# A change to a kernel

A Trainium2 kernel in raw Bass. Each change is traced through the code before it is run; then its result is given, and at the end why.

## The inputs

From the reference program:

~~~python
kernel_name = 'mk_gnn_resnorm_d2_gnn_r32_2c7373'
~~~

The reference program's inputs, by name, type and shape:

~~~text
x: float32 [3125, 256]
src: int32 [50000]
dst: int32 [50000]
edge_attr_3: float32 [50000, 3]
edge_weight: float32 [50000]
L0_gnn_Wn: float32 [3, 256, 256]
L0_gnn_bn: float32 [3, 256]
L0_gnn_Ws: float32 [3, 256, 256]
L0_gnn_bs: float32 [3, 256]
L1_gnn_W: float32 [256, 256]
L1_gnn_a_src: float32 [8, 32]
L1_gnn_a_dst: float32 [8, 32]
L1_gnn_edge_W: float32 [256, 3]
L1_gnn_edge_b: float32 [256]
L1_gnn_bias: float32 [256]
~~~

## The kernel

This version passes the check below. Parts that the changes do not touch are left out, as marked.

~~~python
from contextlib import ExitStack
import numpy as np
import concourse.bass as bass
from concourse import mybir
F32 = mybir.dt.float32
BF16 = mybir.dt.bfloat16
I32 = mybir.dt.int32
ALU = mybir.AluOpType
ACT = mybir.ActivationFunctionType
X = mybir.AxisListType.X
P = 128
SHIFT = 7
N = 3125
D = 256
E = 50000
HOPS = 3
HEADS = 8
HD = D // HEADS
EF = 3
U = 8
NW = 26
USED = (N + P - 1) // P
FULLW = N // P
EC = 392
LAST = E - (P - 1) * EC
PADN = USED * P
GROUPS = EC // U
REC = 8
HX = D + HEADS
HW = HD + 1
HR = HX + HEADS
FC = 32
BIG = 1.0e38
EPS = 1e-5
HI = 32
UP = 30
WEIGHED = 14
TURNED = 24
RUNG = 12
LOW = 512
CODE0 = 0x3000
LOW_BITS = 9
TAILW = 64
LOK = P
DST_BEAT = 1.05
PAD_STEP = 7
FINAL = [(0, 9, 9), (9, 18, 18), (18, USED, 21)]
NC = 416
NCD = NC + 16
NB = NC // 16
NQ = NC // 4
GC = 512
OWN_GROUPS = 4
OWN = 2 * OWN_GROUPS * GC
GW = GC // P
NG = (N + GC - 1) // GC
TAIL = N - (NG - 1) * GC
NT = USED * P
NA = 10
MIDWAY = 14
WBITS = 5
LOCAL = 9
SPLITS = 11
ROWS_STORED = 2 * (NG - 1)
BEATS = [n * USED + w + 1 for n in range(HOPS * NG) for w in range(USED) if n % NG < NG - 1 or w % 4 == 0]
WIDE = PADN * GC
TAIL0 = (NG - 1) * WIDE
SPARE0 = TAIL0 + PADN * TAILW + 4 * TAILW
CELLS = 10038528
FILLS = 18
FILL = CELLS // (P * FILLS)
FOUND = U * (U + 1) // 2 * P
FIRST = (U - 1) * P
assert GC == LOW and TAIL <= TAILW and SPARE0 + P * U <= CELLS and P * FILLS * FILL == CELLS and CELLS < 1 << 24
assert CODE0 + 2 * PADN < 0x7f00
assert GROUPS % 2 == 1 and PADN * (PADN + 1) + PADN < 1 << 24
assert (P - 1) * PAD_STEP + NCD <= N
assert USED <= 1 << WBITS and 4 * WBITS <= 24
assert 0 < LAST < EC and EC % U == 0
assert NC % 16 == 0 and NC % U == 0 and NC >= (E + USED * (P - 1)) // P
def build(nc, x, src, dst, edge_attr, edge_weight, Wn, bn, Ws, bs, W, a_src, a_dst, edge_W, edge_b, bias, out):
    with ExitStack() as ctx:
        def sb(name, shape, dt=F32, where=ctx):
            return where.enter_context(nc.sbuf_tensor(name, shape, dt))
        def sem(name):
            return ctx.enter_context(nc.semaphore(name))
        def dram(name, shape):
            return nc.dram_tensor(name, shape, F32, kind="Internal").ap()
        rows_dst = dram("rows_by_dst", [P * NCD, REC])
        adj = dram("adjacency", [CELLS, 1])
        hh_dram = dram("gat_rows", [NW * P, HR])
        he_dram = dram("gat_h_by_edge", [NQ, P, 4 * HX])
# ... lines 93 to 103 left out
        low_c = sb("low_c", [P, 1])
        wT = sb("wT", [P, 2 * HOPS, 2, D])
        w1T = sb("w1T", [P, 2, D + 2 * HEADS])
        bcol = sb("bcol", [P, HOPS, 2])
# ... lines 108 to 111 left out
        rec = sb("rec", [P, NCD, REC])
        digits = sb("digits", [P, OWN + 2 * NC])
        window_row = digits[0:1, OWN:OWN + 2 * NC].rearrange("p (r c) -> p r c", r=2)
        sort = ExitStack()
        pads = sb("pads", [P, NCD * REC], F32, sort)
# ... lines 117 to 122 left out
        hcur = sb("hcur", [P, USED, D])
        xT = hcur[:, :, :].rearrange("p w d -> p (w d)").rearrange("p (q n) -> p q n", q=2)
        acc = sb("acc", [P, NW, HX])
        work = ExitStack()
# ... lines 127 to 164 left out
        earlier = sb("earlier", [P, 2 * P], F32, work)
        ohlo = sb("ohlo", [P, 2, U, LOK], BF16, work)
        TERMS = 2 * P + LOK + 1
# ... lines 168 to 230 left out
        psum = ctx.enter_context(nc.psum_tensor("psum", [P, 8 * 512], F32))
        bank = [psum[:, 512 * i:512 * i + 512] for i in range(8)]
# ... lines 233 to 267 left out
        s_tab = sem("table_copied")
        s_look = sem("table_read")
        s_upd = sem("table_updated")
# ... lines 271 to 357 left out
        def nodes(t):
            return t.rearrange("(w p) d -> p w d", p=P)
        def window_word(engine, g, n=1):
            return nc.values_load_multi_w_load_instructions(
                quad_windows[0:1, bass.ds(g, n)], engines=(engine,), min_val=0, max_val=(1 << 4 * WBITS) - 1,
                skip_runtime_bounds_check_because="four counts of the USED windows, less one, of WBITS bits each")[1]
        def window_of(eng, word, j):
            return eng.compute_val((word >> WBITS * j) & (1 << WBITS) - 1).with_bounds(min_val=0, max_val=NW - 1)
        def windows(engine, g, n=1):
            eng = {mybir.EngineType.PE: nc.tensor, mybir.EngineType.DVE: nc.vector}[engine]
            return [window_of(eng, word, j) for word in window_word(engine, g, n) for j in range(4)]
        def split(eng, parts, full, sem_, q):
            for i in range(3):
                nc.vector.tensor_copy(parts[i], full).then_inc(sem_, 1)
                eng.wait_ge(sem_, q + 2 * i + 1)
                if i < 2:
                    nc.vector.tensor_tensor(full, full, parts[i], ALU.subtract).then_inc(sem_, 1)
                    eng.wait_ge(sem_, q + 2 * i + 2)
        def width(g):
            return GC if g < NG - 1 else TAIL
        def group_windows(g):
            return range(GW * g, min(GW * g + GW, USED))
        def tile_of(g, w):
            wide = GC if g < NG - 1 else TAILW
            at = g * WIDE + w * P * wide
            return adj[at:at + P * wide, :].rearrange("(p c) o -> p (c o)", p=P)[:, 0:width(g)]
        quads = [(b, min(4, NB - b)) for b in range(0, NB, 4)]
        def pair_rows(p):
            return psum[:, (4 + 2 * p) * 512:(6 + 2 * p) * 512]
        def pair_totals(p):
            return bank[3][:, 0:3 * U]
        def found_at(j):
            return sum(U - i for i in range(j)) * P
        def own_term(g, b):
            return digits[:, (2 * g + b) * GC:(2 * g + b + 1) * GC]
        G_BANK = (0, 4, 4)
        def clear(eng, i, s_done):
            eng.dma_start(adj[i * P * FILL:(i + 1) * P * FILL, :].rearrange("(p c) o -> p (c o)", p=P),
                          zeros[:, :]).then_inc(s_done, 16)
        ahead_x = [(w, min(2, USED - w)) for w in range(0, USED, 2)]
        def pairs_of(t):
            return t.rearrange("p (a b) -> p a b", b=2)
        block = ctx.enter_context(nc.Block())
        @block.sync
        def _(sp):
            most, whole = P - 16, P - 1
            sp.wait_ge(s_blank, 2)
            for t, v, s_done in ((dst_i, dst, s_ends_in), (src_i, src, s_ends_in), (w_in, edge_weight, s_in)):
                rows = v[0:whole * EC].rearrange("(p c) -> p c", c=EC)
                if t is w_in:
                    sp.wait_ge(s_blank, 5)
                sp.dma_start(t[0:most, :], rows[0:most, :]).then_inc(s_done, 16)
                sp.dma_start(t[most:whole, :], rows[most:whole, :]).then_inc(s_done, 16)
# ... lines 411 to 436 left out
            for m in range(1, 2 * HOPS + 1):
                sp.wait_ge(s_wT_pe, m)
                mat = W if m == 2 * HOPS else (Wn, Ws)[m % 2][m // 2]
                sp.dma_start(wraw[:, :, :], mat.rearrange("(a p) k -> p a k", p=P)).then_inc(s_w, 16)
            sp.wait_ge(s_split, 5)
            sp.wait_ge(s_ones, 1)
            for j in range(4):
# ... lines 444 to 447 left out
                for b in range(3):
                    r0 = FC * j + 27 + b
                    sp.dma_start(ew_j[r0:r0 + 1, j, :], ew_parts[EF:EF + 1, b, :]).then_inc(s_small, 16)
            sp.wait_ge(s_adj, 16 * (EC - GROUPS))
            sp.wait_ge(s_adj_last, 16 * GROUPS)
            sp.wait_ge(s_place, GROUPS)
            sp.wait_ge(s_upd, U // 2 * GROUPS)
            sp.wait_ge(s_tab, U // 2 * GROUPS + 1)
            def store_rows(w0, w1):
                sp.wait_ge(s_kept, min(w1, USED))
                rows = nodes(hh_dram)[:, w0:w1, :]
                sp.dma_start(rows[:, :, 0:HX], x0[:, w0:w1, :]).then_inc(s_hst, 16)
                sp.dma_start(rows[:, :, HX:HR], s_src[:, w0:w1, :]).then_inc(s_hst, 16)
# ... lines 461 to 478 left out
            def load_kept(g):
                sp.dma_start(gath[:, g % 4, :, 0:HX],
                             he_dram[g, :, :].rearrange("p (c d) -> p c d", c=4)).then_inc(s_ld[g % 4], 16)
# ... lines 482 to 503 left out
            for w0, w1, split_at in FINAL:
                for a, b, s_done in ((w0, split_at, s_fin), (split_at, w1, s_fin_v)):
# ... lines 506 to 509 left out
                    else:
                        on_vector += b - a
                    sp.wait_ge(s_done, on_act if s_done is s_fin else on_vector)
                    full = min(b, FULLW)
                    sp.dma_start(nodes(out[a * P:full * P, :]), hcur[:, a:full, :]).then_inc(s_out, 16)
# ... lines 515 to 518 left out
        def _(pool):
# ... lines 520 to 543 left out
            for t in range(GROUPS):
                for c in range(t * U, t * U + U):
# ... lines 546 to 552 left out
                    pool.indirect_dma_start(
                        out=adj, in_=total[:, c:c + 1],
                        out_offset=bass.IndirectOffsetOnAxis(ap=place[:, 0, c:c + 1], axis=0),
                        in_offset=None, compute_op=ALU.add if t else ALU.bypass).then_inc(s_adj_last if c % U == U - 1 else s_adj, 16)
            pool.wait_ge(s_place, GROUPS)
            pool.wait_ge(s_fill, 2 + 16)
            pool.wait_ge(s_rec, 6)
# ... lines 560 to 582 left out
            def scale_rows(b, first):
                for q in range(4):
                    g = 4 * b + q
                    pool.wait_ge(s_ld[q], 16 * (b + 1))
                    if not first:
                        pool.wait_ge(s_mm, 4 * (g - 3))
                    nc.gpsimd.tensor_tensor(
                        val[:, q, :, 0:D].rearrange("p c (h d) -> p c h d", h=HEADS),
                        gath[:, q, :, 0:HX].rearrange("p c (h d) -> p c h d", d=HW)[:, :, :, 0:HD],
                        s_sb[:, bass.ds(4 * g, 4), :].unsqueeze(3).broadcast_to([P, 4, HEADS, HD]),
                        ALU.mult).then_inc(s_val, 1)
# ... lines 594 to 602 left out
        def flat(t):
            return t.rearrange("p a b -> p (a b)")
        @block.tensor
        def _(pe):
            def g_multiply(k, w):
                n = k * USED + w
                if n >= 2:
                    pe.wait_ge(s_G, n - 1)
                h = xT if k == 0 else ht
                for b in range(2):
                    i = pe.matmul(bank[G_BANK[k] + n % 2][:, 0:D], h[:, b, w * P:(w + 1) * P], wT[:, 2 * k, b, :], start=b == 0,
                                  stop=b == 1)
                i.then_inc(s_gm, 1)
# ... lines 616 to 631 left out
                    i.then_inc(s_wT_pe, 1)
                    yield
                pe.wait_ge(s_x, 32)
                pe.wait_ge(s_wT, 2 * HOPS + 3)
                for k, (w, n) in enumerate(ahead_x):
                    if k >= 2:
                        pe.wait_ge(s_xT, k - 1)
                    for a in range(n):
                        for b in range(2):
                            i = pe.transpose(bank[k % 2][:, b * D + a * P:b * D + (a + 1) * P],
                                             x_in[:, w + a, b * P:(b + 1) * P], identf[:, :])
                    i.then_inc(s_xt, 1)
                    yield
                pe.wait_ge(s_xT, len(ahead_x))
                for w in range(USED):
                    g_multiply(0, w)
                    yield
            def own_product(m):
                g, b = divmod(m, 2)
                for a in range(2):
                    i = pe.matmul(bank[m % 2][:, :], wT[:, 1, a, b * P:(b + 1) * P], xT[:, a, g * GC:(g + 1) * GC],
                                  start=a == 0, stop=a == 1)
                i.then_inc(s_xt, 1)
            def key_rows(t, p, cold):
                if not cold:
                    pe.wait_ge(s_dup, U * t - U)
                pe.wait_ge(s_kst, t + 1)
                for j in range(U):
                    i = pe.transpose(pair_rows(p)[:, j * P:(j + 1) * P], kst[:, p, j:j + 1].broadcast_to([P, P]), identf[:, :])
                i.then_inc(s_row, 1)
            def pair_sums(t, p, cold, last=False):
                pe.wait_ge(s_dup, U * t + U)
                pe.wait_ge(s_taken, 2 * t + (2 if last else 3))
                pe.wait_ge(s_oth, t + 1)
                if not cold:
                    pe.wait_ge(s_ptot, t)
                pe.nop(nofuse=True)
                for f in range(U):
                    for j in range(f + 1):
                        at = found_at(j) + (f - j) * P
                        i = pe.matmul(pair_totals(p)[:, 3 * f:3 * f + 3], found[:, p, at:at + P],
                                      w_parts[:, bass.ds(t * U + j, 1), :].rearrange("p c k -> p (c k)") if j else w_first[:, p, :],
                                      start=j == 0, stop=j == f and (f < U - 1 or last), skip_group_check=True)
                if not last:
                    i = pe.matmul(pair_totals(p)[:, 3 * U - 3:3 * U], ahead[:, p, :],
# ... lines 677 to 679 left out
            def count(t, p, first=False, last=False, kept=True):
                pe.wait_ge(s_lo, t + 1)
                for j in range(U):
                    window = ohhi[:, bass.ds(t * U + j, 1), :].rearrange("p c k -> p (c k)") if kept else ohhi_t[:, p, j, :]
                    i = pe.matmul(bank[2][0:HI, 0:LOK], window, ohlo[:, p, j, :], start=first and j == 0,
                                  stop=last and j == U - 1, skip_group_check=True)
                i.then_inc(s_hist, 1)
# ... lines 687 to 695 left out
            for _ in products:
                pass
            with pe.Fori(UP // 2, GROUPS // 2) as t:
                key_rows(2 * t + 1, 1, False)
                pair_sums(2 * t, 0, False)
# ... lines 701 to 703 left out
                count(2 * t + 1, 1)
            pair_sums(GROUPS - 1, 0, False, True)
            count(GROUPS - 1, 0, False, True)
            pe.wait_ge(s_G, USED)
            for m in range(2 * OWN_GROUPS):
# ... lines 709 to 719 left out
            def spread(t, s, n, cold):
                h, rows = bank[3 + s][0:HI, :], bank[5 + s]
                if cold:
                    pe.wait_ge(s_hkey, 9)
                    pe.wait_ge(s_exc, 2)
                    pe.wait_ge(s_hi, GROUPS + 4)
                else:
                    pe.wait_ge(s_hiTs, n - 1)
# ... lines 728 to 742 left out
            def rank_step(t, p, first, last=False):
                for s in range(2):
# ... lines 745 to 749 left out
                    for half in range(2):
                        pe.wait_ge(s_tab, U // 2 * t + 2 * s + half + 1)
                        for j in (2 * half, 2 * half + 1):
                            pe.matmul(bank[7 * s][:, j * LOK:(j + 1) * LOK], ohhiT[:, 4 * s + j, :],
                                      table[:, half, :], start=True, stop=True, skip_group_check=True).then_inc(s_look, 1)
                        if s == 0 and half == 0:
                            pe.wait_ge(s_lo, GROUPS + t + 1)
                            pe.nop(nofuse=True)
                        for j in (2 * half, 2 * half + 1):
# ... lines 759 to 770 left out
            rank_step(GROUPS - 1, 0, False, True)
            pe.wait_ge(s_rank, 2 * GROUPS)
            pe.wait_ge(s_xT, len(ahead_x) + 2 * OWN_GROUPS)
            pe.wait_ge(s_G, USED)
            def means(g):
                pe.wait_ge(s_res, 2 * g + 2)
                for b in range(2):
                    i = pe.matmul(bank[6][:, 0:width(g)], mean_w[:, :], zt[:, b, 0:width(g)], start=b == 0, stop=b == 1)
                i.then_inc(s_mean, 1)
            def variances(g):
                pe.wait_ge(s_sq, 2 * g + 2)
                for b in range(2):
                    i = pe.matmul(bank[7][:, 0:width(g)], mean_w[:, :], et[:, b, 0:width(g)], start=b == 0, stop=b == 1)
                i.then_inc(s_var, 1)
            def project(w):
                pe.wait_ge(s_ht, NG * (HOPS - 1) + w // GW + 1)
                if w >= 2:
                    pe.wait_ge(s_kept, w - 1)
                for b in range(2):
                    i = pe.matmul(bank[4 + w % 2][:, 0:D + 2 * HEADS], ht[:, b, w * P:(w + 1) * P], w1T[:, b, :],
                                  start=b == 0, stop=b == 1)
                i.then_inc(s_lin, 1)
            def behind(k, g, w):
                beside_tail = g == NG - 2
                if k == HOPS - 1 and g >= 0:
                    if w == (3 if beside_tail else 2):
                        means(g)
                    if w == (8 if beside_tail else 6):
                        variances(g)
                    if not beside_tail and w >= 12 and w % 2 == 0 and w // 2 - 6 < len(group_windows(g)):
                        project(GW * g + w // 2 - 6)
                first_w = 14 if beside_tail else 8
                if (g >= 0 and k < HOPS - 1 or g < 0 and k > 0) and w >= first_w and w % 3 == 2:
                    a, b = (k, g) if g >= 0 else (k - 1, NG - 1)
                    if (w - first_w) // 3 < len(group_windows(b)):
                        pe.wait_ge(s_ht, NG * a + b + 1)
                        g_multiply(a + 1, GW * b + (w - first_w) // 3)
            def turn_tail(k):
                pe.wait_ge(s_tail, 2 * k + 1)
                for b in range(2):
                    i = pe.transpose(bank[2 * ((k * NG + NG - 1) % 2) + b][:, 0:TAIL], tail_rows[:, b * P:(b + 1) * P],
                                     identf[0:TAIL, 0:TAIL])
                i.then_inc(s_tail, 1)
            def hop(k, g):
                n = k * NG + g
                cols = slice(g * GC, g * GC + width(g))
                sums = [bank[2 * (n % 2) + b][:, 0:width(g)] for b in range(2)]
                if 2 <= n < NG * (HOPS - 1) + 2:
                    pe.wait_ge(s_free, n - 1)
                elif n >= 2:
                    pe.wait_ge(s_res, 2 * (n - 1 - NG * (HOPS - 1)))
                if k:
                    pe.wait_ge(s_ht, NG * (k - 1) + g + 1)
                h = ht if k else xT
                tail_sums = bank[2 * (n % 2)][0:TAIL, 0:D]
                for a in range(2):
                    if g == NG - 1:
                        pe.matmul(tail_sums, h[:, a, cols], wT[:, 2 * k + 1, a, :], start=a == 0, stop=False)
                for b in range(0 if g == NG - 1 or k == 0 and g < OWN_GROUPS else 2):
                    for a in range(2):
                        pe.matmul(sums[b], wT[:, 2 * k + 1, a, b * P:(b + 1) * P], h[:, a, cols], start=a == 0, stop=False)
                table_g = (g_even, g_odd)[k % 2]
                for w in range(USED):
                    q = n * USED + w
                    if g == 0:
                        pe.wait_ge(s_G, USED * k + w + 1)
                    pe.wait_ge(s_a[q % NA], 16 * (q // NA + 1))
                    if g == NG - 1:
                        i = pe.matmul(tail_sums, a_t[:, q % NA, 0:TAIL], table_g[:, w, :], start=False, stop=w == USED - 1)
                    else:
                        for b in range(2):
                            i = pe.matmul(sums[b], table_g[:, w, b * P:(b + 1) * P], a_t[:, q % NA, 0:width(g)],
                                          start=k == 0 and g < OWN_GROUPS and w == 0, stop=w == USED - 1)
                    i.then_inc(s_amm, 1)
                    if k and g == 0 and w == 0:
                        turn_tail(k - 1)
                    behind(k, g - 1, w)
            for k in range(HOPS):
                for g in range(NG):
                    hop(k, g)
            turn_tail(HOPS - 1)
            project(GW * (NG - 2))
            project(GW * (NG - 2) + 1)
            means(NG - 1)
            project(GW * (NG - 2) + 2)
            variances(NG - 1)
            for w in range(GW * (NG - 2) + 3, USED):
                project(w)
            pe.wait_ge(s_brk, 1)
            pe.wait_ge(s_kept, USED)
            for i, (b, n) in enumerate(quads):
                if i >= 2:
                    pe.wait_ge(s_kTs, i - 1)
                for q in range(n):
                    t = pe.transpose(bank[4 + i % 2][:, q * P:(q + 1) * P], keys[:, (b + q) * P:(b + q + 1) * P],
                                     identf[:, :])
# ... lines 867 to 875 left out
            def los_row(g, q):
                pe.nop(nofuse=True)
                for j in range(4):
                    i = pe.transpose(bank[0][:, 0:256].bitcast(BF16)[:, j * P:(j + 1) * P],
                                     lo_b[:, bass.ds(4 * g + j, 1)].broadcast_to([P, P]), identb[:, :])
                i.then_inc(s_lrow, 1)
# ... lines 882 to 916 left out
            def transpose_alpha(b):
                pe.wait_ge(s_al, 2 * (b + 1))
                pe.wait_ge(s_eaTs, 4 * b + 9)
                pe.nop(nofuse=True)
                pe.transpose(bank[1][:, 256:256 + P], al_stage, identf[:, :]).then_inc(s_alT, 1)
# ... lines 922 to 942 left out
            def attend(b, first):
                for q in range(4):
                    g = 4 * b + q
                    pe.wait_ge(s_oneh, g + 1)
                    pe.wait_ge(s_val, g + 1)
                    pe.wait_ge(s_vx, g + 1)
                    for j in range(4):
                        if not (first and q < 2):
                            pe.wait_ge(s_add, 4 * (g - 2) + j + 1)
                        pe.matmul(bank[4 * (q % 2) + j][:, 0:HX], onehot[:, q // 2, 4 * (q % 2) + j, :], val[:, q, j, :],
                                  start=True, stop=True).then_inc(s_mm, 1)
# ... lines 954 to 957 left out
        def _(act):
# ... lines 959 to 967 left out
            def store_g(k, w):
                n = k * USED + w
                act.wait_ge(s_gm, n + 1)
                nc.scalar.copy((g_even, g_odd)[k % 2][:, w, :], bank[G_BANK[k] + n % 2][:, 0:D]).then_inc(s_G, 1)
            def first_stores():
                for m in range(2 * HOPS):
                    act.wait_ge(s_wT_pe, m + 1)
                    nc.scalar.copy(wT[:, m, :, :], bank[m % 2][:, :].rearrange("p (a o) -> p a o", a=2)).then_inc(s_wT, 1)
                    yield
                act.wait_ge(s_wT_pe, 2 * HOPS + 1)
# ... lines 978 to 988 left out
                for k, (w, n) in enumerate(ahead_x):
                    act.wait_ge(s_xt, k + 1)
                    nc.scalar.copy(xT[:, :, w * P:(w + n) * P],
                                   bank[k % 2][:, :].rearrange("p (q e) -> p q e", q=2)[:, :, 0:n * P]).then_inc(s_xT, 1)
                    yield
                for w in range(USED):
                    store_g(0, w)
                    yield
            distance = digits[:, 0:FIRST]
            def compare_first(t, p, cold=False, first=False):
                act.wait_ge(s_row, t + 1)
                if not first:
                    act.wait_ge(s_oth, t)
                nc.scalar.activation(distance, pair_rows(p)[:, P:U * P], ACT.Square, bias=key_f[:, bass.ds(t * U, 1)],
                                     scale=-1.0).then_inc(s_far, 1)
                act.wait_ge(s_far, t + 1)
                if not cold:
                    act.wait_ge(s_tot, t - 1)
                    act.wait_ge(s_left, 3 * t - 3)
                nc.scalar.activation(found[:, p, P:U * P], distance, ACT.Relu, bias=ones[:, 0:1], scale=-2.0,
                                     accum_out=others[:, p:p + 1]).then_inc(s_oth, 1)
            act.wait_ge(s_cell, 2)
            stores = first_stores()
            compare_first(0, 0, True, True)
            for t in range(UP):
                compare_first(t + 1, (t + 1) % 2, t == 0)
                if t >= WEIGHED:
                    for _ in range(3):
                        next(stores, None)
            for _ in stores:
                pass
            with act.Fori(UP // 2, GROUPS // 2) as t:
                compare_first(2 * t + 1, 1)
                compare_first(2 * t + 2, 0)
            for m in range(2 * OWN_GROUPS):
                act.wait_ge(s_xt, len(ahead_x) + m + 1)
                nc.scalar.activation(own_term(m // 2, m % 2), bank[m % 2][:, :], ACT.Identity,
                                     bias=bcol[:, 0, m % 2:m % 2 + 1]).then_inc(s_xT, 1)
            act.wait_ge(s_ex, 2)
            nc.scalar.copy(table[:, 0, :], bank[2][0:HI, 0:LOK]).then_inc(s_tab, 1)
            def store_hiT(g, s):
                act.wait_ge(s_hiT, g + 1)
                nc.scalar.copy(ohhiT[:, 4 * s:4 * s + 4, :],
                               bank[3 + s][0:HI, :].rearrange("p (a e) -> p a e", a=4)).then_inc(s_hiTs, 1)
            def step(t, last=False):
                for j in range(1, U, 2):
                    act.wait_ge(s_upd, U // 2 * t + j // 2 + 1)
                    nc.scalar.copy(table[:, (j // 2 + 1) % 2, :], bank[2][0:HI, 0:LOK]).then_inc(s_tab, 1)
                    if j % 4 == 1 and not (last and j == 5):
                        store_hiT(2 * t + j // 4 + 1, 1 - j // 4)
            store_hiT(0, 0)
            step(0)
            with act.Fori(1, GROUPS - 1) as t:
                step(t)
            step(GROUPS - 1, True)
            def store_tail(n):
                nc.scalar.copy(tail_rows, bank[2 * (n % 2)][0:TAIL, 0:D]).then_inc(s_tail, 1)
            def store_window(w):
                act.wait_ge(s_lin, w + 1)
                if w % GW == 0:
                    act.wait_ge(s_amm, USED * NG * (HOPS - 1))
                nc.scalar.copy(x0[:, w, :], bank[4 + w % 2][:, 0:HX])
                nc.scalar.copy(s_src[:, w, :], bank[4 + w % 2][:, HX:HX + HEADS]).then_inc(s_kept, 1)
            for k in range(HOPS):
                for g in range(NG):
                    n = k * NG + g
                    wide = width(g)
                    sums = [bank[2 * (n % 2) + b][:, 0:wide] for b in range(2)]
                    if k == 0 and g < OWN_GROUPS:
                        act.wait_ge(s_free, n + 1)
                        if n:
                            act.wait_ge(s_ht, n)
                        for b in range(2):
                            nc.scalar.activation(et[:, b, :], zt[:, b, :], ACT.Exp).then_inc(s_act, 1)
                        for w in group_windows(g):
                            store_g(k + 1, w)
                    elif k < HOPS - 1:
                        act.wait_ge(s_amm, USED * (n + 1))
                        if n:
                            act.wait_ge(s_ht, n)
                        if g == NG - 1:
                            store_tail(n)
                            act.wait_ge(s_tail, 2 * k + 2)
                        for b in range(2):
                            nc.scalar.activation(et[:, b, 0:wide], sums[b], ACT.Exp, bias=bcol[:, k, b:b + 1]).then_inc(s_act, 1)
                        for b in range(2):
                            i = nc.scalar.activation(zt[:, b, 0:wide], sums[b], ACT.Identity, bias=bcol[:, k, b:b + 1])
                        i.then_inc(s_free, 1)
                        for w in group_windows(g):
                            if k == 1 and w == 0:
                                act.wait_ge(s_amm, USED * NG)
                            store_g(k + 1, w)
                    else:
                        for b in range(2):
                            act.wait_ge(s_dev, 2 * g + b + 1)
# ... lines 1084 to 1091 left out
                        elif g == NG - 2:
# ... lines 1093 to 1097 left out
                            store_window(w0 + 1)
                        else:
                            for w in range(w0 + 3, USED):
                                store_window(w)
            def stage_recs(b, p):
                e = rec[:, bass.ds(16 * b, 16), 2:8].bitcast(BF16)
                for a in range(3):
                    nc.scalar.copy(fst[:, p, :, 9 * a:9 * a + 9].rearrange("p c (b f) -> p c b f", b=3),
                                   e[:, :, 4 * a:4 * a + 3].unsqueeze(2).broadcast_to([P, 16, 3, 3]))
                nc.scalar.copy(fst[:, p, :, 27:30], e[:, :, 3].unsqueeze(2).broadcast_to([P, 16, 3])).then_inc(s_fst, 1)
            def store_features(g, q):
                act.wait_ge(s_eaT, g + 1)
                nc.scalar.copy(eaT[:, q % 2, :], bank[1][:, 0:P // 2].bitcast(BF16)).then_inc(s_eaTs, 1)
# ... lines 1111 to 1118 left out
            def store_alpha(b):
                act.wait_ge(s_alT, b + 1)
                nc.scalar.copy(alT[:, bass.ds(b, 1), :].rearrange("p b e -> p (b e)"),
                               bank[1][:, 256:256 + P]).then_inc(s_alTs, 1)
# ... lines 1123 to 1144 left out
            def copy_s_src(g, q, b):
                act.wait_ge(s_g[q], 64 * (b + 1))
                nc.scalar.copy(s_sb[:, bass.ds(4 * g, 4), :], gath[:, q, :, HX:HR]).then_inc(s_ssc, 1)
# ... lines 1148 to 1164 left out
            def distances(g, q):
                for c in range(4):
                    i = nc.scalar.activation(far[:, q % 2, c, :], iota_f[:, 0:P], ACT.Square,
                                             bias=lo_s[:, bass.ds(4 * g + c, 1)], scale=-1.0)
                i.then_inc(s_off, 1)
            def onehots(g, q):
                act.wait_ge(s_off, g + 1)
                nc.scalar.activation(onehot[:, q // 2, 4 * (q % 2):4 * (q % 2) + 4, :], far[:, q % 2, :, :], ACT.Relu,
                                     bias=ones[:, 0:1], scale=-1.0).then_inc(s_oneh, 1)
            def attend(b, first, last):
                for q in range(4):
                    g = 4 * b + q
                    if not (last and q == 3):
                        if not (first and q == 0):
                            act.wait_ge(s_oneh, g)
                        distances(g + 1, q + 1)
                    if not first:
                        act.wait_ge(s_mm, 4 * (g - 3))
                    onehots(g, q)
# ... lines 1184 to 1196 left out
        def _(dve):
# ... lines 1198 to 1217 left out
            def pair_cells():
# ... lines 1219 to 1238 left out
                v.tensor_tensor(cell[:, :].rearrange("p (t j) -> p t j", j=U), cell[:, :].rearrange("p (t j) -> p t j", j=U),
                                spare_f[:, :].unsqueeze(1).broadcast_to([P, GROUPS, U]), ALU.subtract).then_inc(s_cell, 1)
                dve.wait_ge(s_in, 16 * 6)
                dve.wait_ge(s_rec, 5)
# ... lines 1243 to 1271 left out
            def low_onehots(t, p):
                v.tensor_tensor(ohlo[:, p, :, :].rearrange("p c (a b) -> p c a b", b=2),
                                lo_d[:, bass.ds(t * U, U), :].unsqueeze(2).broadcast_to([P, U, LOK // 2, 2]),
                                pairs_of(iota_b[:, :]).unsqueeze(1).broadcast_to([P, U, LOK // 2, 2]),
                                ALU.is_equal).then_inc(s_lo, 1)
            def count_onehots(t, p, cold, kept=False):
                if not cold:
                    dve.wait_ge(s_hist, t - 1)
                to = ohhi[:, bass.ds(t * U, U), :] if kept else ohhi_t[:, p, :, :]
                v.tensor_tensor(to.rearrange("p c (a b) -> p c a b", b=2),
                                hi_d[:, bass.ds(t * U, U), :].unsqueeze(2).broadcast_to([P, U, HI // 2, 2]),
                                pairs_of(iota_b[:, 0:HI]).unsqueeze(1).broadcast_to([P, U, HI // 2, 2]),
                                ALU.is_equal).then_inc(s_hi, 1)
                low_onehots(t, p)
            def stage(t, p):
                v.tensor_copy(kst[:, p, :], key_f[:, bass.ds(t * U, U)]).then_inc(s_kst, 1)
# ... lines 1288 to 1316 left out
            def take_totals(t, p):
                dve.wait_ge(s_tot, t + 1)
                v.tensor_reduce(total[:, bass.ds(t * U, U)], pair_totals(p).rearrange("p (c k) -> p c k", k=3), X,
                                ALU.add).then_inc(s_ptot, 1)
# ... lines 1321 to 1330 left out
            def two_rounds(t, kept=False):
                find_pairs(2 * t, 0, False)
                take_totals(2 * t - 1, 1)
                count_onehots(2 * t, 0, False, kept)
                find_pairs(2 * t + 1, 1, False)
                take_totals(2 * t, 0)
                count_onehots(2 * t + 1, 1, False, kept)
# ... lines 1338 to 1348 left out
            take_totals(GROUPS - 1, 0)
            dve.wait_ge(s_hist, GROUPS)
            v.tensor_copy(hist[:, :], bank[2][0:HI, 0:LOK]).then_inc(s_hd, 1)
            v.tensor_reduce(in_window[:, 0:1], bank[2][0:HI, 0:LOK], X, ALU.add).then_inc(s_hd, 1)
# ... lines 1353 to 1368 left out
            for c in range(0, TURNED * U, TURNED * U // 4):
                n = TURNED * U // 4
                v.tensor_tensor(ohhi[:, c:c + n, :].rearrange("p c (a b) -> p c a b", b=2),
                                hi_d[:, c:c + n, :].unsqueeze(2).broadcast_to([P, n, HI // 2, 2]),
                                pairs_of(iota_b[:, 0:HI]).unsqueeze(1).broadcast_to([P, n, HI // 2, 2]),
                                ALU.is_equal).then_inc(s_hi, 1)
            dve.wait_ge(s_xT, len(ahead_x) + 2 * OWN_GROUPS)
            dve.wait_ge(s_ex, 3)
            v.tensor_scalar(window_row[:, 0, :], bank[3][0:1, 0:NC], -1.0, None, ALU.add).then_inc(s_exc, 1)
# ... lines 1378 to 1384 left out
            def ranks(t, p, first, last=False):
# ... lines 1386 to 1389 left out
                for q in range(2):
# ... lines 1391 to 1401 left out
                    if q == 0:
                        dve.wait_ge(s_lo, GROUPS + t + 1)
                    v.tensor_tensor(terms[:, :, 2 * P:2 * P + LOK],
                                    bank[7 * q][:, 0:4 * LOK].rearrange("p (c n) -> p c n", c=4),
# ... lines 1406 to 1418 left out
            ranks(1, 1, False)
            with dve.Fori(1, GROUPS // 2) as t:
                ranks(2 * t, 0, False)
                ranks(2 * t + 1, 1, False)
            ranks(GROUPS - 1, 0, False, True)
            def split_features():
                dve.wait_ge(s_dback, 16)
                full = digits[:, 0:4 * NCD].rearrange("p (c f) -> p c f", f=4)
                v.tensor_copy(full, rec[:, :, 3:7]).then_inc(s_split, 1)
                dve.wait_ge(s_split, 6)
                rb = rec[:, :, 2:8].bitcast(BF16)
                split(dve, [rb[:, :, 4 * i:4 * i + 4] for i in range(3)], full, s_split, 6)
                filled_b = rec[:, 0:NC, 3:4].bitcast(BF16)[:, :, 1]
                v.tensor_scalar(lo_si[:, :], rec_i[:, 0:NC, 1], P - 1, None, ALU.bitwise_and).then_inc(s_los, 1)
                dve.wait_ge(s_los, 1)
                v.tensor_copy(lo_s[:, :], lo_si[:, :]).then_inc(s_los, 1)
                dve.wait_ge(s_los, 2)
                v.scalar_tensor_tensor(out=lo_s[:, :], in0=lo_s[:, :], scalar=1.0, in1=filled_b, op0=ALU.add,
                                       op1=ALU.mult).then_inc(s_los, 1)
                v.tensor_copy(keep_f[:, :], rec_i[:, 0:NC, 1]).then_inc(s_los, 1)
                dve.wait_ge(s_los, 4)
                v.tensor_scalar(lo_s[:, :], lo_s[:, :], -1.0, None, ALU.add).then_inc(s_los, 1)
                v.scalar_tensor_tensor(out=lo_si[:, :].bitcast(F32), in0=keep_f[:, :], scalar=1.0, in1=filled_b,
                                       op0=ALU.add, op1=ALU.mult).then_inc(s_los, 1)
                dve.wait_ge(s_los, 5)
                v.tensor_copy(lo_b[:, 0:NC], lo_s[:, :]).then_inc(s_los, 1)
                v.memset(lo_b[:, NC:], 0.0).then_inc(s_los, 1)
            dve.wait_ge(s_amm, 1)
            v.memset(ht[:, :, N:NT], 0.0).then_inc(s_htz, 1)
            for k in range(HOPS):
                for g in range(NG):
                    n = k * NG + g
                    cols = slice(g * GC, g * GC + width(g))
                    wide = width(g)
                    sums = [bank[2 * (n % 2) + b][:, 0:wide] for b in range(2)]
                    if k == HOPS - 1 and g == NG - 2:
                        split_features()
                    if k == 0 and g < OWN_GROUPS:
                        dve.wait_ge(s_xT, len(ahead_x) + 2 * OWN_GROUPS)
                        dve.wait_ge(s_amm, USED * (n + 1))
                        for b in range(2):
                            i = v.tensor_tensor(zt[:, b, :], sums[b], own_term(g, b), ALU.add)
                        i.then_inc(s_free, 1)
                    if k < HOPS - 1:
                        for b in range(2):
                            dve.wait_ge(s_act, 2 * n + b + 1)
                            v.tensor_scalar(et[:, b, 0:wide], et[:, b, 0:wide], 1.0, -1.0, ALU.min, ALU.add).then_inc(s_em, 1)
                        dve.wait_ge(s_free, n + 1)
                        dve.wait_ge(s_em, 2 * n + 2)
                        for b in range(2):
                            i = v.scalar_tensor_tensor(out=ht[:, b, cols], in0=zt[:, b, 0:wide], scalar=0.0,
                                                       in1=et[:, b, 0:wide], op0=ALU.max, op1=ALU.add)
                        i.then_inc(s_ht, 1)
                        continue
                    if g < NG - 1:
                        dve.wait_ge(s_amm, USED * (n + 1))
                    else:
                        dve.wait_ge(s_tail, 2 * HOPS)
                    if g:
                        dve.wait_ge(s_sq, 2 * g)
                    for b in range(2):
                        v.scalar_tensor_tensor(out=zt[:, b, 0:wide], in0=sums[b], scalar=bcol[:, k, b:b + 1],
                                               in1=xT[:, b, cols], op0=ALU.add, op1=ALU.add).then_inc(s_res, 1)
                    dve.wait_ge(s_mean, g + 1)
                    for b in range(2):
# ... lines 1484 to 1494 left out
            K = alT
# ... lines 1496 to 1509 left out
            def dst_onehots(g, q, first):
                dve.wait_ge(s_lrow, g + 1)
                if not first:
                    dve.wait_ge(s_hd_, 2 * (g - 1))
                v.tensor_scalar(ohT[:, q % 2, :], bank[0][:, 0:256].bitcast(BF16),
                                lane_f[:, 0:1], None, ALU.is_equal).then_inc(s_ohT, 1)
            def multiply(n, q, p, first):
                dve.wait_ge(s_relu, n + 1)
                dve.wait_ge(s_hd_, n + 1)
                if not first:
                    dve.wait_ge(s_dot, n // 2 - 1)
                v.tensor_tensor(prod[:, q % 2, 2 * p:2 * p + 2, :], er[:, q % 2, 2 * p:2 * p + 2, :],
                                psum[:, (4 + 2 * p) * 512:(6 + 2 * p) * 512]
                                .rearrange("p (c e) -> p c e", c=2)[:, :, 0:HX], ALU.mult).then_inc(s_prod, 1)
            def take_dots(g, q):
                dve.wait_ge(s_prod, 2 * g + 2)
                v.tensor_reduce(dot[:, bass.ds(4 * g, 4), :].rearrange("p c h -> p (c h)"),
                                prod[:, q % 2, :, :].rearrange("p c (h d) -> p (c h) d", d=HW), X, ALU.add).then_inc(s_dot, 1)
            def alpha(b, first):
                dve.wait_ge(s_dot, 4 * (b + 1))
                dve.wait_ge(s_ssc, 4 * (b + 1))
                al, do = (z[:, bass.ds(16 * b, 16), :].rearrange("p c h -> p (c h)") for z in (s_sb, dot))
                v.tensor_tensor(al, al, do, ALU.add).then_inc(s_al, 1)
                dve.wait_ge(s_al, 2 * b + 1)
                if not first:
                    dve.wait_ge(s_alT, b)
                v.scalar_tensor_tensor(out=al_stage, in0=al, scalar=0.2, in1=al, op0=ALU.mult, op1=ALU.max).then_inc(s_al, 1)
# ... lines 1537 to 1557 left out
            def score(b, first, second):
                for q in range(4):
                    g = 4 * b + q
                    dst_onehots(g + 1, q + 1, first and q == 0)
                    multiply(2 * g, q, 0, first and q < 2)
                    if not (first and q == 0):
                        take_dots(g - 1, q - 1)
                    multiply(2 * g + 1, q, 1, first and q < 2)
                    if q == 2 and not first:
                        alpha(b - 1, second)
                    if q == 3 and not first and not second:
                        scan_chunks(b - 2)
# ... lines 1570 to 1581 left out
            def in_line(t):
                return t.rearrange("h (b c) -> h c b", c=16)
# ... lines 1584 to 1622 left out
            def lower_first(b):
                v.scalar_tensor_tensor(out=dotT[:, b, :], in0=sdeT[:, b, :], scalar=cin[:, b, 0:1], in1=dotT[:, b, :],
                                       op0=ALU.subtract, op1=ALU.min).then_inc(s_first, 1)
            def lower_last(b):
                dve.wait_ge(s_first, b + 1)
                v.scalar_tensor_tensor(out=alT[:, b, :], in0=alT[:, b, :], scalar=cin[:, b, 1:2], in1=dotT[:, b, :],
                                       op0=ALU.subtract, op1=ALU.min).then_inc(s_mx, 1)
# ... lines 1630 to 1635 left out
            def add(n, k, w):
                dve.wait_ge(s_mm, n + 1)
                if not (isinstance(n, int) and n < 2):
                    dve.wait_ge(s_add, n - 1)
                a = (acc, x0)[k % 2][:, bass.ds(w, 1), :].rearrange("p c d -> p (c d)")
                v.tensor_tensor(a, a, bank[k][:, 0:HX], ALU.add).then_inc(s_add, 1)
            def exp_columns(g, q, first):
                if not first:
                    dve.wait_ge(s_mm, 4 * (g - 3))
                v.tensor_reduce(val[:, q, :, D:HX], s_sb[:, bass.ds(4 * g, 4), :].unsqueeze(3), X,
                                ALU.max).then_inc(s_vx, 1)
# ... lines 1647 to 1670 left out
            def divide(w):
                a = acc[:, bass.ds(w, 1), 0:D].rearrange("p c (h d) -> p (c h) d", h=HEADS)
                v.tensor_tensor(a, a, s_src[:, bass.ds(w, 1), :].rearrange("p c h -> p (c h)").unsqueeze(2)
                                .broadcast_to([P, HEADS, HD]), ALU.mult).then_inc(s_div, 1)
            def stats(w):
                dve.wait_ge(s_sum2, w + 1)
                v.bn_stats(x0[:, bass.ds(w, 1), 0:6].rearrange("p c d -> p (c d)"),
                           hcur[:, bass.ds(w, 1), :].rearrange("p c d -> p (c d)")).then_inc(s_bn, 1)
            def settle(i, w0, w1):
                dve.wait_ge(s_bn, w1)
                for w in range(w0, w1):
                    ins = v.bn_aggr(stat[:, w, 0:2], x0[:, w, 0:6])
                ins.then_inc(s_aggr, 1)
                dve.wait_ge(s_aggr, i + 1)
                v.tensor_scalar(stat[:, w0:w1, 1], stat[:, w0:w1, 1], EPS, None, ALU.add).then_inc(s_ln, 1)
            def scales(i, w0, w1):
                dve.wait_ge(s_sq, 2 * NG + 1 + i)
                v.reciprocal(stat[:, w0:w1, 3], stat[:, w0:w1, 2]).then_inc(s_ln, 1)
                dve.wait_ge(s_ln, 4 + 3 * i)
                v.scalar_tensor_tensor(out=stat[:, w0:w1, 0], in0=stat[:, w0:w1, 0], scalar=-1.0, in1=stat[:, w0:w1, 3],
                                       op0=ALU.mult, op1=ALU.mult).then_inc(s_ln, 1)
# ... lines 1692 to 1707 left out
_INS = ['x', 'src', 'dst', 'edge_attr_3', 'edge_weight', 'L0_gnn_Wn', 'L0_gnn_bn', 'L0_gnn_Ws', 'L0_gnn_bs',
        'L1_gnn_W', 'L1_gnn_a_src', 'L1_gnn_a_dst', 'L1_gnn_edge_W', 'L1_gnn_edge_b', 'L1_gnn_bias']
def kernel(**inputs):
# ... lines 1711 to 1714 left out
    for name in _INS:
        a = np.ascontiguousarray(inputs[name])
        arrays[f"in_{name}"] = a
        args.append(nc.dram_tensor(f"in_{name}", a.shape, mybir.dt.from_np(a.dtype), kind="ExternalInput").ap())
    out = nc.dram_tensor("out_0", (N, D), F32, kind="ExternalOutput").ap()
# ... lines 1720 to 1723 left out
~~~

## The check

Each version is built for the chip and then run in the instruction-level simulator with its race detector on. The run must end, and the outputs must be finite and agree with the reference within bounds. A version can fail by a data race, a semaphore race, a deadlock, NaN or inf, wrong values, a read of memory that it has not written, or a refusal by the build. The simulator fills memory that was never written with NaN and refuses most reads of bytes that still belong to an earlier tile.

## Change 1, to the kernel above

~~~diff
--- before.py
+++ after.py
@@ -51,6 +51,7 @@
 NQ = NC // 4
 GC = 512
 OWN_GROUPS = 4
+OWN_FIRST = 2
 OWN = 2 * OWN_GROUPS * GC
 GW = GC // P
 NG = (N + GC - 1) // GC
@@ -71,6 +72,7 @@
 FILL = CELLS // (P * FILLS)
 FOUND = U * (U + 1) // 2 * P
 FIRST = (U - 1) * P
+assert OWN_FIRST + OWN_GROUPS == NG - 1
 assert GC == LOW and TAIL <= TAILW and SPARE0 + P * U <= CELLS and P * FILLS * FILL == CELLS and CELLS < 1 << 24
 assert CODE0 + 2 * PADN < 0x7f00
 assert GROUPS % 2 == 1 and PADN * (PADN + 1) + PADN < 1 << 24
@@ -389,7 +391,10 @@
         def found_at(j):
             return sum(U - i for i in range(j)) * P
         def own_term(g, b):
-            return digits[:, (2 * g + b) * GC:(2 * g + b + 1) * GC]
+            at = 2 * (g - OWN_FIRST) + b
+            return digits[:, at * GC:(at + 1) * GC]
+        def own_stored(k, g):
+            return k == 0 and OWN_FIRST <= g < OWN_FIRST + OWN_GROUPS
         G_BANK = (0, 4, 4)
         def clear(eng, i, s_done):
             eng.dma_start(adj[i * P * FILL:(i + 1) * P * FILL, :].rearrange("(p c) o -> p (c o)", p=P),
@@ -647,7 +652,7 @@
                     g_multiply(0, w)
                     yield
             def own_product(m):
-                g, b = divmod(m, 2)
+                g, b = OWN_FIRST + m // 2, m % 2
                 for a in range(2):
                     i = pe.matmul(bank[m % 2][:, :], wT[:, 1, a, b * P:(b + 1) * P], xT[:, a, g * GC:(g + 1) * GC],
                                   start=a == 0, stop=a == 1)
@@ -826,7 +831,7 @@
                 for a in range(2):
                     if g == NG - 1:
                         pe.matmul(tail_sums, h[:, a, cols], wT[:, 2 * k + 1, a, :], start=a == 0, stop=False)
-                for b in range(0 if g == NG - 1 or k == 0 and g < OWN_GROUPS else 2):
+                for b in range(0 if k == 0 or g == NG - 1 else 2):
                     for a in range(2):
                         pe.matmul(sums[b], wT[:, 2 * k + 1, a, b * P:(b + 1) * P], h[:, a, cols], start=a == 0, stop=False)
                 table_g = (g_even, g_odd)[k % 2]
@@ -840,11 +845,17 @@
                     else:
                         for b in range(2):
                             i = pe.matmul(sums[b], table_g[:, w, b * P:(b + 1) * P], a_t[:, q % NA, 0:width(g)],
-                                          start=k == 0 and g < OWN_GROUPS and w == 0, stop=w == USED - 1)
+                                          start=own_stored(k, g) and w == 0, stop=w == USED - 1)
                     i.then_inc(s_amm, 1)
                     if k and g == 0 and w == 0:
                         turn_tail(k - 1)
                     behind(k, g - 1, w)
+            pe.wait_ge(s_tab, U // 2 * GROUPS + 1)
+            for g in range(OWN_FIRST):
+                for b in range(2):
+                    for a in range(2):
+                        pe.matmul(bank[2 * g + b][:, :], wT[:, 1, a, b * P:(b + 1) * P], xT[:, a, g * GC:(g + 1) * GC],
+                                  start=a == 0, stop=False)
             for k in range(HOPS):
                 for g in range(NG):
                     hop(k, g)
@@ -1022,7 +1033,7 @@
                 compare_first(2 * t + 2, 0)
             for m in range(2 * OWN_GROUPS):
                 act.wait_ge(s_xt, len(ahead_x) + m + 1)
-                nc.scalar.activation(own_term(m // 2, m % 2), bank[m % 2][:, :], ACT.Identity,
+                nc.scalar.activation(own_term(OWN_FIRST + m // 2, m % 2), bank[m % 2][:, :], ACT.Identity,
                                      bias=bcol[:, 0, m % 2:m % 2 + 1]).then_inc(s_xT, 1)
             act.wait_ge(s_ex, 2)
             nc.scalar.copy(table[:, 0, :], bank[2][0:HI, 0:LOK]).then_inc(s_tab, 1)
@@ -1054,7 +1065,7 @@
                     n = k * NG + g
                     wide = width(g)
                     sums = [bank[2 * (n % 2) + b][:, 0:wide] for b in range(2)]
-                    if k == 0 and g < OWN_GROUPS:
+                    if own_stored(k, g):
                         act.wait_ge(s_free, n + 1)
                         if n:
                             act.wait_ge(s_ht, n)
@@ -1453,7 +1464,7 @@
                     sums = [bank[2 * (n % 2) + b][:, 0:wide] for b in range(2)]
                     if k == HOPS - 1 and g == NG - 2:
                         split_features()
-                    if k == 0 and g < OWN_GROUPS:
+                    if own_stored(k, g):
                         dve.wait_ge(s_xT, len(ahead_x) + 2 * OWN_GROUPS)
                         dve.wait_ge(s_amm, USED * (n + 1))
                         for b in range(2):
~~~

### Trace

1. Hunks in order.
- Constant `OWN_FIRST = 2`, and an assert on `NG`.
- `own_term` indexes `digits` from group 2; new predicate `own_stored(k, g)`.
- `own_product`: groups 2..5 rather than 0..3 (reads `xT`, banks 0 and 1).
- `hop`: no own matmuls at k = 0 except the tail's; `start=` now follows `own_stored`.
- PE, before the hops: a wait on `s_tab` and eight matmuls into banks 0..3.
- ACT: `own_term(OWN_FIRST + m // 2, ...)` as output; its hop branch chosen by `own_stored`.
- DVE: its add branch chosen by `own_stored`. `s_free`, `zt` and `et` change producers for groups 0 and 1.

2. Constants. NG = ceil(3125/512) = 7, so 2 + 4 = 6 = NG - 1 and the assert holds. TAIL = 53, USED = 25, GROUPS = 49. `own_term(2,0)` gives at = 0 and `own_term(5,1)` gives at = 7, ending at column 4096 = OWN. `window_row` begins at OWN, so there is no overlap. DVE calls `own_term(g, b)` only under `own_stored`, hence g = 2..5; ACT writes with g = 2..5. Writer and reader agree: m = 0 is group 2, half 0, on PE, ACT and DVE alike.

3. `own_product` for m = 0..7 reads `xT` columns 1024..3071. `xT` is stored window by window up to 3200 columns, counted by `s_xT` to 13 (`ahead_x`), and PE waited for that count before the g_multiply(0) products. The lines around the call are partly left out, but the bank parity and `s_xt` counts do not change.

4. The group sums, by value. Each group needs own product + bias + neighbour sum exactly once.
- g = 0, 1: own product in the new matmuls; hop has `range(0 ...)` and `start=False`, so the neighbour matmuls accumulate; the bias comes from ACT's `bias=bcol[:, k, b:b + 1]` in the `elif k < HOPS - 1` branch.
- g = 2..5: `start` at w = 0 overwrites, DVE adds `own_term`, which already holds the bias, and ACT's Exp takes `zt` without bias.
- g = 6: `tail_sums` starts from its own matmul as before.
At k = 1 and 2 `own_stored` is false and the own matmuls run in hop. No group gets the bias twice or misses its own product.

5. Do the partial sums survive? The new loop uses bank 2g + b: 0, 1 for g = 0 and 2, 3 for g = 1. hop uses `bank[2 * (n % 2) + b]`, the same banks for n = 0 and 1. As the Trainium skill states on PSUM, a `first_mm` matmul clears the bits of the whole bank over the quadrants it writes, so a later start in banks 0..3 before use would lose the sum. Between the new matmuls and hop(0,1), PE issues hop(0,0), which has no start and writes only banks 0 and 1. `behind(0, -1, w)` needs k > 0. During hop(0,1), `behind(0, 0, w)` issues g_multiply(1, 0..3) at w = 8, 11, 14, 17 into `G_BANK[1] + n % 2`, banks 4 and 5. Banks 2 and 3 stay intact. Outputs are 128 partitions by 512 columns, so a = 0 clears and sets the full bank and a = 1 adds.

6. Are banks 0..3 free when the new matmuls write?
- Bank 2: last read by ACT's final `nc.scalar.copy(table[:, ...], bank[2]...)`. Copies: 1 + 4·49 = 197, and the new wait is `U // 2 * GROUPS + 1` = 197. rank_step's own waits only reach 4·48 + 4 = 196, so the new wait is what covers the last copy.
- Bank 3: `store_hiT` reads it for s = 0. The last call of all is in step(48) at j = 1, before the copies of j = 3, 5, 7 on ACT. ACT is strict FIFO by the Trainium skill, and the 197th increment comes from a later copy on that engine. DVE's read of `bank[3][0:1, 0:NC]` precedes `s_exc`, which `spread` waited for.
- Bank 0: rank_step writes `bank[7 * s]`, read by `ranks`; PE waits `s_rank, 2 * GROUPS`. The lines of `ranks` that increment it are left out.
- Banks 0 and 1 were also read by the `own_term` stores and `store_g`; PE waits `s_xT, len(ahead_x) + 2 * OWN_GROUPS` and `s_G, USED`.
No printed reader is left unordered.

7. Could the new wait hang PE? ACT's 197th copy waits `s_upd` 196, which PE's rank_step supplies before the loop. Only ACT increments `s_tab` in the printed lines. PE is not needed again before the copy, so the wait is met.

8. `s_free` has two producers: is any wait ambiguous? Now ACT increments for n = 0, 1, DVE for n = 2..5, ACT again from n = 6. DVE at n = 1 waits `s_free, n + 1` = 2 before reaching its first increment, so values 1 and 2 are ACT's alone. ACT at n = 5 waits `s_free` 6 before its n = 6 increment, so 3..6 are DVE's. PE's hop(0,2) waits 1 and hop(0,3) waits 2. Every value has one source, ordered in turn.

9. PSUM reuse. hop(0,2) overwrites banks 0 and 1 after `s_free` 1, incremented by ACT's last Identity, which follows both Exps and the other Identity on a FIFO engine. DVE does not read the sums for n = 0 and 1. hop(0,4) waits for `s_free` 3, DVE's add of n = 2. Each bank has one reader per group.

10. n = 0: ACT waits `s_amm` 25, writes `et`, then `zt`; DVE waits `s_act` 1, 2 and `s_free` 1 before reading. n = 1: ACT waits `s_ht` 1, so DVE has finished with both buffers. n = 2: DVE writes `zt` after its wait on `s_amm` 75, which PE supplies only after its own wait on `s_ht` 2 in hop(0,2), so DVE's own n = 1 reads are complete, and ACT's n = 1 writes were seen through `s_free` 2; ACT then waits `s_free` 3 and `s_ht` 2 before Exp into `et`. n = 3: DVE writes `zt` after `s_act` 5, 6, so ACT's Exp reads are finished. n = 6: ACT waits `s_ht` 6 before writing either. Every handover has its wait.

11. Is the earlier content of `zt` or `et` still in use when ACT writes at n = 0? Their allocation is left out. ACT's wait on `s_amm` 25 follows PE's `s_rank` wait, so the ranking counted there is over; the only printed DVE work beside it is the memset of `ht` columns N.. . The rest of that overlap cannot be checked from the printed lines.

12. Progress. DVE n = 2 waits `s_amm` 75, that is, hop(0,2), whose g_multiply(1, 4..7) waits `s_ht` 2 and `s_G`. ACT's group 1 pass does those stores before it waits for `s_free` 3. No cycle forms. At g = 0 and 1, `store_g(1, w)` writes `g_odd` as the other branch does; the `k == 1` wait does not apply.

13. Operands: the new matmuls read `wT[:, 1, ...]` and `xT`, present since `s_wT` and `s_xT`, and write one 512-column fp32 bank each, which is legal. ACT reads PSUM and writes SBUF.

14. Weighing. No fault was found. The riskiest new access is the early write into banks 2 and 3 while the ranking drains; `pe.wait_ge(s_tab, U // 2 * GROUPS + 1)` closes it. What remains uncertain is the left-out `ranks` tail and the placement of `zt` and `et`. The forecast is a pass.

Verdict before the run: it passes the check (chance of passing: 85 in 100).

### Result

The version passed the check. It also gave the right result on a Trainium2 chip.

## Why change 1 passed

A near version failed with a data race:

~~~text
PsumBankConflict: PSUM bank conflict (core 0): PE WRITE(psum) and the earlier Activation READ(psum) both use PSUM bank 2, partitions 0-31, and nothing orders them: the earlier instruction is Activation instruction #454 and engine PE is only synchronized with Activation instructions through #453.
Prior Instruction I-13259 : ACT TensorCopy wait:S[table_updated]>=196 out=[dt.float32@table_set:[[256, 32], [1, 128]]] in=[dt.float32@psum_set+1024:[[4096, 32], [1, 128]]]  update:S[table_copied]++1
[cut]
~~~

From that version to this one:

~~~diff
--- before.py
+++ after.py
@@ -851,4 +851,5 @@
                         turn_tail(k - 1)
                     behind(k, g - 1, w)
+            pe.wait_ge(s_tab, U // 2 * GROUPS + 1)
             for g in range(OWN_FIRST):
                 for b in range(2):
~~~

The change makes the own products of groups 0 and 1 after the ranking, right ahead of the hops, straight into banks 0 to 3. The easiest break is bank 2: ACT's `nc.scalar.copy(table[:, (j // 2 + 1) % 2, :], bank[2][0:HI, 0:LOK])` still reads it as the ranking ends.

There are 1 + 4·49 = 197 copies, while the waits printed in `rank_step`, `U // 2 * t + 2 * s + half + 1`, reach at most 4·48 + 4 = 196. The line `pe.wait_ge(s_tab, U // 2 * GROUPS + 1)` waits for all 197 before the first `start=a == 0` into bank 2.

The near version lacks exactly that line. Its message names the pair: a PE write to bank 2, partitions 0-31, against ACT's TensorCopy waiting on `[table_updated]>=196`, the last copy, with PE synchronized one ACT instruction short. The rule, that two engines may not touch one bank and quadrant unordered, comes from the message and from the Trainium skill's PSUM page.

Before the change, PE's first write to bank 2 after the ranking came in hop(0,1), after the `s_a` waits on adjacency loads; SP's own `sp.wait_ge(s_tab, U // 2 * GROUPS + 1)` is printed, and it likely stood before those loads, whose lines are left out.

The partial sums last because nothing printed starts a group in banks 0 to 3 before hop(0,0) and hop(0,1) add to them.

The trace in hindsight. The forecast was right. Step 6 decided it: 197 copies against 196 covered, closed by the new wait; the near version fails exactly there.

A false statement, in step 1: `et` does not change producer for groups 0 and 1. ACT's Exp writes it before and after the change, and only the input moves from `zt` to the sums. Step 1 also leaves out that groups 4 and 5 go the other way, with `s_free` and `zt` passing from ACT to DVE. Step 12 holds on a recount: the g_multiply(1, 4..7) calls run in `behind(0, 1, w)` during hop(0,2) and wait `s_ht` 2, and `s_G` there asks n - 1, at most 25 + 7 - 1 = 31, while ACT gives 33 by its group 1 pass.

Steps 6 (bank 0, `ranks`), 11 (`zt`, `et` placement) and 3 (lines around the call) rested on left-out lines; the pass settles them for the simulator, and the chip run gave the right result.

To carry over. When a PSUM write is moved earlier, count the last read of each target bank by the other engines and check that the writer's waits reach that full count, not one short.
